# Rebalancing of the routing and tail work: token-count copy moved to ScalarE, expert-choice steps respaced, pad writes, stack loads and weight loads regrouped on the DMA queue

A Trainium2 kernel in raw Bass, reviewed for correctness before it was run.

## The reference

~~~python
import numpy as np
import jax
import jax.numpy as jnp
def _softmax(x, axis=-1):
    return jax.nn.softmax(x, axis=axis)
def _gelu(x):
    return jax.nn.gelu(x, approximate=True)
def _silu(x):
    return jax.nn.silu(x)
def _sigmoid(x):
    return jax.nn.sigmoid(x)
def _layernorm(x, axis=-1, eps=1e-05):
    m = jnp.mean(x, axis=axis, keepdims=True)
    v = jnp.var(x, axis=axis, keepdims=True)
    return (x - m) / jnp.sqrt(v + eps)
def _scatter_add(tgt, idx, src, axis=0):
    return tgt.at[idx].add(src)
def _segment_sum(src, seg, n):
    return jax.ops.segment_sum(src, seg, n)
kernel_name = 'mk_metaformer_d1_conv_nchw512_r4_e4b340'
def setup_inputs(seed: int=0):
    np.random.seed(seed)
    _w = jnp.asarray
    def _rec_inputs():
        import jax
        import jax.numpy as jnp
        _gk = jax.random.key(seed)
        x = 7.22e-05 + 1 * jax.random.normal(jax.random.fold_in(_gk, 1), (16, 128, 32, 32), jnp.float32)
        return x
    x = _rec_inputs()
    def _L0_conv_setup():
        import jax, jax.numpy as jnp
        import numpy as np
        NUM_HEADS = 8
        HEAD_SIZE = 16
        N_EMBED = 128
        key = jax.random.key(seed)
        ks = jax.random.split(key, 6)
        B, C, H, W = (16, N_EMBED, 32, 32)
        x = jax.random.normal(ks[0], (B, C, H, W), dtype=jnp.float32)
        s = 1.0 / np.sqrt(N_EMBED)
        Wq = jax.random.normal(ks[1], (NUM_HEADS, N_EMBED, HEAD_SIZE), dtype=jnp.float32) * s
        Wk = jax.random.normal(ks[2], (NUM_HEADS, N_EMBED, HEAD_SIZE), dtype=jnp.float32) * s
        Wv = jax.random.normal(ks[3], (NUM_HEADS, N_EMBED, HEAD_SIZE), dtype=jnp.float32) * s
        Wproj = jax.random.normal(ks[4], (NUM_HEADS * HEAD_SIZE, N_EMBED), dtype=jnp.float32) * s
        bproj = jax.random.normal(ks[5], (N_EMBED,), dtype=jnp.float32) * 0.01
        return {'x': x, 'Wq': Wq, 'Wk': Wk, 'Wv': Wv, 'Wproj': Wproj, 'bproj': bproj}
    _L0_conv_all = _L0_conv_setup()
    _L0_conv_in = {k: v for k, v in _L0_conv_all.items() if k in ('Wq', 'Wk', 'Wv', 'Wproj', 'bproj')}
    del _L0_conv_all
    def _L0_ffn_setup():
        import jax, jax.numpy as jnp
        import numpy as np
        MIN_EXPERT_CAPACITY = 4
        EPS = 1e-09
        CAPACITY_FACTOR = 2.0
        def cumsum_exclusive(t, axis):
            return jnp.cumsum(t, axis=axis) - t
        def safe_one_hot(idx, depth):
            return jax.nn.one_hot(idx, depth + 1)[..., :depth]
        def top2_gating(x, w_gating):
            b, n, d = x.shape
            e = w_gating.shape[-1]
            raw_gates = jax.nn.softmax(jnp.einsum('bnd,de->bne', x, w_gating), axis=-1)
            gate_1 = jnp.max(raw_gates, axis=-1)
            index_1 = jnp.argmax(raw_gates, axis=-1)
            mask_1 = jax.nn.one_hot(index_1, e, dtype=raw_gates.dtype)
            gates_without_top1 = raw_gates * (1.0 - mask_1)
            gate_2 = jnp.max(gates_without_top1, axis=-1)
            index_2 = jnp.argmax(gates_without_top1, axis=-1)
            mask_2 = jax.nn.one_hot(index_2, e, dtype=raw_gates.dtype)
            denom = gate_1 + gate_2 + EPS
            gate_1 = gate_1 / denom
            gate_2 = gate_2 / denom
            density_1 = jnp.mean(mask_1, axis=-2)
            density_1_proxy = jnp.mean(raw_gates, axis=-2)
            loss = jnp.mean(density_1_proxy * density_1) * float(e * e)
            capacity = max(min(n, int(n * 2 * CAPACITY_FACTOR / e)), MIN_EXPERT_CAPACITY)
            cap_f = float(capacity)
            pos1 = cumsum_exclusive(mask_1, axis=-2) * mask_1
            mask_1 = mask_1 * (pos1 < cap_f).astype(mask_1.dtype)
            mask_1_count = jnp.sum(mask_1, axis=-2, keepdims=True)
            mask_1_flat = jnp.sum(mask_1, axis=-1)
            pos1 = jnp.sum(pos1, axis=-1)
            gate_1 = gate_1 * mask_1_flat
            pos2 = (cumsum_exclusive(mask_2, axis=-2) + mask_1_count) * mask_2
            mask_2 = mask_2 * (pos2 < cap_f).astype(mask_2.dtype)
            mask_2_flat = jnp.sum(mask_2, axis=-1)
            pos2 = jnp.sum(pos2, axis=-1)
            gate_2 = gate_2 * mask_2_flat
            combine = gate_1[..., None, None] * mask_1_flat[..., None, None] * jax.nn.one_hot(index_1, e, dtype=x.dtype)[..., None] * safe_one_hot(pos1.astype(jnp.int32), capacity)[..., None, :] + gate_2[..., None, None] * mask_2_flat[..., None, None] * jax.nn.one_hot(index_2, e, dtype=x.dtype)[..., None] * safe_one_hot(pos2.astype(jnp.int32), capacity)[..., None, :]
            dispatch = (combine > 0).astype(combine.dtype)
            return (dispatch, combine, loss)
        key = jax.random.key(seed)
        k_x, k_g, k_w1, k_w2 = jax.random.split(key, 4)
        b, n, d, e, h = (2, 1024, 128, 16, 512)
        x = jax.random.normal(k_x, (b, n, d), dtype=jnp.float32)
        w_gating = jax.random.normal(k_g, (d, e), dtype=jnp.float32) / np.sqrt(d)
        w1 = jax.random.normal(k_w1, (e, d, h), dtype=jnp.float32) / np.sqrt(d)
        w2 = jax.random.normal(k_w2, (e, h, d), dtype=jnp.float32) / np.sqrt(h)
        return {'x': x, 'w_gating': w_gating, 'w1': w1, 'w2': w2}
    _L0_ffn_all = _L0_ffn_setup()
    _L0_ffn_in = {k: v for k, v in _L0_ffn_all.items() if k in ('w_gating', 'w1', 'w2')}
    del _L0_ffn_all
    return {'x': x, 'L0_conv_Wq': _L0_conv_in['Wq'], 'L0_conv_Wk': _L0_conv_in['Wk'], 'L0_conv_Wv': _L0_conv_in['Wv'], 'L0_conv_Wproj': _L0_conv_in['Wproj'], 'L0_conv_bproj': _L0_conv_in['bproj'], 'L0_ffn_w_gating': _L0_ffn_in['w_gating'], 'L0_ffn_w1': _L0_ffn_in['w1'], 'L0_ffn_w2': _L0_ffn_in['w2']}
def reference(x, L0_conv_Wq, L0_conv_Wk, L0_conv_Wv, L0_conv_Wproj, L0_conv_bproj, L0_ffn_w_gating, L0_ffn_w1, L0_ffn_w2):
    import jax
    import jax.numpy as jnp
    def _L0_conv_ref(x, Wq, Wk, Wv, Wproj, bproj):
        import jax, jax.numpy as jnp
        import numpy as np
        NUM_HEADS = 8
        HEAD_SIZE = 16
        N_EMBED = 128
        B, C, H, W = x.shape
        T = H * W
        xs = jnp.reshape(x, (B, T, C))
        q = jnp.einsum('btc,hcd->bhtd', xs, Wq)
        k = jnp.einsum('btc,hcd->bhtd', xs, Wk)
        v = jnp.einsum('btc,hcd->bhtd', xs, Wv)
        scale = 1.0 / jnp.sqrt(jnp.asarray(HEAD_SIZE, dtype=x.dtype))
        scores = jnp.einsum('bhtd,bhsd->bhts', q, k) * scale
        att = jax.nn.softmax(scores, axis=-1)
        out = jnp.einsum('bhts,bhsd->bhtd', att, v)
        out = jnp.transpose(out, (0, 2, 1, 3)).reshape(B, T, -1)
        out = out @ Wproj + bproj
        return jnp.reshape(out, (B, C, H, W))
    def _L0_ffn_ref(x, w_gating, w1, w2):
        import jax, jax.numpy as jnp
        import numpy as np
        MIN_EXPERT_CAPACITY = 4
        EPS = 1e-09
        CAPACITY_FACTOR = 2.0
        def cumsum_exclusive(t, axis):
            return jnp.cumsum(t, axis=axis) - t
        def safe_one_hot(idx, depth):
            return jax.nn.one_hot(idx, depth + 1)[..., :depth]
        def top2_gating(x, w_gating):
            b, n, d = x.shape
            e = w_gating.shape[-1]
            raw_gates = jax.nn.softmax(jnp.einsum('bnd,de->bne', x, w_gating), axis=-1)
            gate_1 = jnp.max(raw_gates, axis=-1)
            index_1 = jnp.argmax(raw_gates, axis=-1)
            mask_1 = jax.nn.one_hot(index_1, e, dtype=raw_gates.dtype)
            gates_without_top1 = raw_gates * (1.0 - mask_1)
            gate_2 = jnp.max(gates_without_top1, axis=-1)
            index_2 = jnp.argmax(gates_without_top1, axis=-1)
            mask_2 = jax.nn.one_hot(index_2, e, dtype=raw_gates.dtype)
            denom = gate_1 + gate_2 + EPS
            gate_1 = gate_1 / denom
            gate_2 = gate_2 / denom
            density_1 = jnp.mean(mask_1, axis=-2)
            density_1_proxy = jnp.mean(raw_gates, axis=-2)
            loss = jnp.mean(density_1_proxy * density_1) * float(e * e)
            capacity = max(min(n, int(n * 2 * CAPACITY_FACTOR / e)), MIN_EXPERT_CAPACITY)
            cap_f = float(capacity)
            pos1 = cumsum_exclusive(mask_1, axis=-2) * mask_1
            mask_1 = mask_1 * (pos1 < cap_f).astype(mask_1.dtype)
            mask_1_count = jnp.sum(mask_1, axis=-2, keepdims=True)
            mask_1_flat = jnp.sum(mask_1, axis=-1)
            pos1 = jnp.sum(pos1, axis=-1)
            gate_1 = gate_1 * mask_1_flat
            pos2 = (cumsum_exclusive(mask_2, axis=-2) + mask_1_count) * mask_2
            mask_2 = mask_2 * (pos2 < cap_f).astype(mask_2.dtype)
            mask_2_flat = jnp.sum(mask_2, axis=-1)
            pos2 = jnp.sum(pos2, axis=-1)
            gate_2 = gate_2 * mask_2_flat
            combine = gate_1[..., None, None] * mask_1_flat[..., None, None] * jax.nn.one_hot(index_1, e, dtype=x.dtype)[..., None] * safe_one_hot(pos1.astype(jnp.int32), capacity)[..., None, :] + gate_2[..., None, None] * mask_2_flat[..., None, None] * jax.nn.one_hot(index_2, e, dtype=x.dtype)[..., None] * safe_one_hot(pos2.astype(jnp.int32), capacity)[..., None, :]
            dispatch = (combine > 0).astype(combine.dtype)
            return (dispatch, combine, loss)
        dispatch, combine, loss = top2_gating(x, w_gating)
        expert_inputs = jnp.einsum('bnd,bnec->ebcd', x, dispatch)
        hidden = jax.nn.relu(jnp.einsum('ebcd,edh->ebch', expert_inputs, w1))
        expert_outputs = jnp.einsum('ebch,ehd->ebcd', hidden, w2)
        output = jnp.einsum('ebcd,bnec->bnd', expert_outputs, combine)
        return output
    def _gn(v, G=32, eps=1e-05):
        B_, C_, H_, W_ = v.shape
        g = v.reshape(B_, G, C_ // G, H_, W_)
        m = jnp.mean(g, axis=(2, 3, 4), keepdims=True)
        s = jnp.var(g, axis=(2, 3, 4), keepdims=True)
        return ((g - m) / jnp.sqrt(s + eps)).reshape(v.shape)
    def _ln_c(v, eps=1e-06):
        m = jnp.mean(v, axis=1, keepdims=True)
        s = jnp.var(v, axis=1, keepdims=True)
        return (v - m) / jnp.sqrt(s + eps)
    def _ln_t(v, eps=1e-05):
        m = jnp.mean(v, axis=-1, keepdims=True)
        s = jnp.var(v, axis=-1, keepdims=True)
        return (v - m) / jnp.sqrt(s + eps)
    def _to_tokens(v):
        B_, C_, H_, W_ = v.shape
        return v.reshape(B_, C_, H_ * W_).transpose(0, 2, 1)
    def _from_tokens(t, like):
        B_, C_, H_, W_ = like.shape
        return t.transpose(0, 2, 1).reshape(B_, C_, H_, W_)
    x = x + _L0_conv_ref(_ln_c(x), L0_conv_Wq, L0_conv_Wk, L0_conv_Wv, L0_conv_Wproj, L0_conv_bproj)
    t = _to_tokens(x)
    t = t + _L0_ffn_ref(_ln_t(t), L0_ffn_w_gating, L0_ffn_w1, L0_ffn_w2)
    x = _from_tokens(t, x)
    return x
_drawn_inputs = setup_inputs
def setup_inputs(seed=0):
    import zlib
    import numpy as np
    out = dict(_drawn_inputs(seed))
    spreads = {}
    factors = {'L0_conv_bproj': 5.471}
    for name, (base, spread) in spreads.items():
        noise = np.random.default_rng([zlib.crc32(name.encode()), seed]).standard_normal(out[name].shape)
        drawn = base * np.exp(spread * noise) if base else spread * noise
        out[name] = jnp.asarray(drawn.astype(out[name].dtype))
    for name, factor in factors.items():
        out[name] = (out[name] * factor).astype(out[name].dtype)
    return out
~~~

## The kernel before

This version passed the check below.

Parts that the change does not touch are left out, as marked.

~~~python
from contextlib import ExitStack
import concourse.bass as bass
from concourse import mybir
FP32 = mybir.dt.float32
BF16 = mybir.dt.bfloat16
I32 = mybir.dt.int32
ALU = mybir.AluOpType
ACT = mybir.ActivationFunctionType
AX = mybir.AxisListType
P = 128
B, C, T = 16, 128, 1024
H, D = 8, 16
HG = 4
G = H // HG
TB = T // P
HALF = T // 2
SCALE = 1.0 / float(D) ** 0.5
LN1_EPS, LN2_EPS = 1e-6, 1e-5
STAGES = G * 2
UNITS = TB * HG
SLOTS = STAGES * UNITS
LEAD = 44
MSLOT = 25
RING = 3
PRING = 16
ALL_STAGES = B * STAGES
BUSY = (3, 4, 5, 6, 7, 20, 21, 22, 23)
WEIGH_AT = [(0, None)] * UNITS
# ... lines 29 to 31 left out
Q_PART = (0, 0, 1, 1, 0, 2)
K_PART = (0, 1, 0, 1, 2, 0)
STACK = 16 * len(Q_PART)
MPARTS = 2
MROWS = MPARTS * HG
E = 16
HID = 512
HC = HID // P
CAP = T * 2 * 2 // E
GATE_EPS = 1e-9
REG = B * T + P
ROWW = C + 4
SKIP = 1 << 20
BLOCKS = 2 * B * T // P + E
XR = 8
WR = 4
WLEAD = 2
TAB_STEPS = 15
ROUTE_A, ROUTE_B = 23, 30
# ... lines 51 to 60 left out
def metaformer(nc, x, wq, wk, wv, wproj, bproj, wgate, w1, w2, out):
    ctx = ExitStack()
    with ctx:
        def sb(name, shape, dt=FP32):
            return ctx.enter_context(nc.sbuf_tensor("sb_" + name, shape, dt))
        def sem(name):
            return ctx.enter_context(nc.semaphore(name))
        x_v = x.rearrange("b c h w -> b c (h w)")
        out_v = out.rearrange("b c h w -> b c (h w)")
        sorted_rows = nc.dram_tensor("sorted_rows", (E * REG + P, ROWW), FP32, kind="Internal").ap()
        expert_out = nc.dram_tensor("expert_out", (2 * B * T, C), FP32, kind="Internal").ap()
        table_dram = nc.dram_tensor("table_dram", (2, 3 * P), I32, kind="Internal").ap()
# ... lines 73 to 162 left out
        banks = ctx.enter_context(nc.psum_tensor("banks", [P, 8, HALF], FP32))
# ... lines 164 to 212 left out
        masks_ready = sem("masks_ready")
        cs_psum = sem("cs_psum")
        cs_taken = sem("cs_taken")
        route_b = sem("route_b")
        routed_parts = sem("routed_parts")
        dest_next = sem("dest_next")
        routed = sem("routed")
        scattered = sem("scattered")
        pads_ready = sem("pads_ready")
        pads_written = sem("pads_written")
        tab_steps = sem("tab_steps")
        tab_out = sem("tab_out")
# ... lines 225 to 243 left out
        gp_passed = sem("gp_passed")
        sp_passed = sem("sp_passed")
        dve_passed = sem("dve_passed")
        SETUP = 21
        SETUP_IDENT, SETUP_WP = 2, 3
        KEY_ROWS = G * (1 + MPARTS)
        WEIGHTS = (2 + 1 + H + 1 + 1) * 16
        END_BLOCKS = BLOCKS - 1
        block = ctx.enter_context(nc.Block())
        @block.sync
        def _(sp):
            def load_x(b):
                wait_apart(sp, sp_passed, xt_psum, 2 * b)
                sp.dma_start(x_in[:, :], x_v[b] if isinstance(b, int) else x_v[bass.ds(b, 1)].rearrange(
                    "a c t -> (a c) t")).then_inc(x_loaded, 16)
            def load_res(b):
                wait_apart(sp, sp_passed, x1_stored, 16 * b)
                wait_apart(sp, sp_passed, lg_psum, b)
                wait_apart(sp, sp_passed, tt_psum, 2 * b)
                sp.dma_start(res[:, :], x_v[b] if isinstance(b, int) else x_v[bass.ds(b, 1)].rearrange(
                    "a c t -> (a c) t")).then_inc(res_loaded, 16)
            def stack(b, g):
                wait_apart(sp, sp_passed, qk_parts, 20 * (b + 1))
                wait_apart(sp, sp_passed, scores_ready, SLOTS * (b - 1) + 2 * UNITS * (g + 1))
                for o, part in ((0, Q_PART), (1, K_PART)):
                    for r, level in enumerate(part):
                        sp.dma_start(stacks[16 * r:16 * r + 16, o, g, :, :],
                                     parts[64 * g:64 * g + 64, o, level, :]).then_inc(stacked[g], 16)
            def load_m(b, s):
                g, half = s % STAGES // 2, s % 2
                wait_apart(sp, sp_passed, m_copied, STAGES * b + s + 1)
                sp.dma_start(qs[STACK:STACK + MROWS, g, :, half * HALF:(half + 1) * HALF],
                             m_row[STACK:STACK + MROWS, :].unsqueeze(1).to_broadcast([MROWS, HG, HALF])).then_inc(
                    m_loaded, 16)
            def store_x1(b):
                wait_apart(sp, sp_passed, x1_ready, 2 * (b + 1))
                dst = x1_all[:, b, :] if isinstance(b, int) else x1_all[:, bass.ds(b, 1), :].rearrange(
                    "p a t -> p (a t)")
                sp.dma_start(dst, x1[:, :]).then_inc(x1_stored, 16)
            sp.dma_start(x_in[:, :], x_v[0]).then_inc(x_loaded, 16)
            for o, w in ((0, wq), (1, wk)):
                sp.dma_start(wq_in[:, o], w.rearrange("h c d -> c h d")).then_inc(weights_in, 16)
            sp.dma_start(wv_sb[:, :, :], wv.rearrange("h c d -> c h d")).then_inc(weights_in, 16)
            sp.dma_start(bias[:, :], bproj.rearrange("(a c) -> a c", a=1).to_broadcast([P, C])).then_inc(weights_in, 16)
# ... lines 288 to 295 left out
            def batch(b, first, last):
# ... lines 297 to 299 left out
                load_m(b, 1)
                if not last:
                    wait_apart(sp, sp_passed, xt_psum, 2 * (b + 2))
                    if not (isinstance(b, int) and b + 2 >= B):
                        load_x(b + 2)
                load_m(b, 2)
                if not last:
                    stack(b + 1, 0)
                load_res(b)
                load_m(b, 3)
                if not last:
                    load_m(b, 4)
            batch(0, True, False)
            with sp.Fori(1, B - 2) as b:
                batch(b, False, False)
            batch(B - 2, False, False)
            batch(B - 1, False, True)
            sp.wait_ge(pv_done, 32 * B)
            sp.dma_start(w1_all, w1.rearrange("e d h -> d e h")).then_inc(w1_loaded, 16)
            sp.dma_start(w2_all, w2.rearrange("e (c p) d -> p e c d", p=P)).then_inc(w2_loaded, 16)
            store_x1(B - 1)
            sp.wait_ge(setup, SETUP)
            sp.dma_start(sorted_rows[E * REG:E * REG + P, :], pad_row[:, :]).then_inc(pads_written, 16)
            sp.wait_ge(pads_ready, 1)
            for e in range(E):
                row = sp.value_load(pad_place[0:1, e:e + 1], min_val=0, max_val=E * REG)
                sp.dma_start(sorted_rows[bass.ds(row, P), :], pad_row[:, :]).then_inc(pads_written, 16)
            sp.wait_ge(tab_steps, TAB_STEPS)
            for n in range(2):
                sp.dma_start(table_dram[n].rearrange("(p c) -> p c", p=P), blk_i[:, n, :]).then_inc(tab_out, 16)
            sp.wait_ge(tab_out, 32)
            sp.dma_start(table[:, :, :], table_dram.rearrange("(o n) b -> o n b", o=1)).then_inc(tab_in, 16)
            sp.wait_ge(tab_in, 16)
            sp.wait_ge(scattered, 256 * B)
            sp.wait_ge(pads_written, 16 * (E + 1))
            sp.wait_ge(pj_psum, 2 * B)
            def load_block(r, s):
                i = XR * r + s
                row = sp.value_load(table[0:1, 1, i:i + 1] if isinstance(i, int) else table[0:1, 1, bass.ds(i, 1)],
                                    min_val=0, max_val=E * REG)
                wait_apart(sp, sp_passed, y_scaled, i - XR + 1)
                wait_apart(sp, sp_passed, dest_copied, i - XR + 1)
                sp.dma_start(blk_in[:, s, :], sorted_rows[bass.ds(row, P), :]).then_inc(blk_loaded[s], 16)
            for s in range(XR):
                load_block(0, s)
            with sp.Fori(1, BLOCKS // XR) as r:
                for s in range(XR):
                    load_block(r, s)
            for s in range(WR):
                sp.wait_ge(y_stored[s], 16 * (BLOCKS // WR))
            def load_y(r, s):
                b = 2 * r + s
                wait_apart(sp, sp_passed, yt_psum, 2 * (b - 1))
                for k in range(2):
                    sp.dma_start(y_in[:, s, k], expert_out[bass.ds(k * B * T + b * T, T), :].rearrange(
                        "(j p) d -> p j d", p=P)).then_inc(y_loaded[s], 16)
            def store_out(r, s):
                b = 2 * r + s
                wait_apart(sp, sp_passed, out_ready, 2 * (b + 1))
                sp.dma_start(out_v[bass.ds(b, 1)].rearrange("a c t -> (a c) t"), o_buf[:, s, :]).then_inc(
                    out_stored[s], 16)
            load_y(0, 0)
# ... lines 362 to 371 left out
        def _(gp):
# ... lines 373 to 394 left out
            step(nc.gpsimd.memset(ones_e[:, :], 1.0))
            step(nc.gpsimd.memset(pad_row[:, :], 0.0))
            gp.wait_ge(setup, n)
            step(nc.gpsimd.memset(pad_row[:, C:C + 1].bitcast(I32), SKIP))
            at_i = 0
            gp.wait_ge(setup, n)
            for pattern, start, cm, num in (
                ([[0, TB], [-1, E]], E, 0, TB * E), ([[REG, E]], 0, 0, E),
                ([[P, TB], [B * T, 2]], 0, 1, TB * 2), ([[0, 1]], 0, 1, 1), ([[1, 3]], 0, 3, 3),
            ):
# ... lines 405 to 422 left out
            def split_qk(b, i):
# ... lines 424 to 430 left out
                wait_apart(gp, gp_passed, qk_copied, 4 * b + i + 1)
                nc.gpsimd.tensor_scalar(parts[:, o, 0, cols], f, 1.0, 0.0, ALU.mult, ALU.add).then_inc(qk_parts, 1)
                for level in (1, 2):
                    wait_apart(gp, gp_passed, qk_parts, done + 2 * level - 1)
                    nc.gpsimd.tensor_tensor(out=f, in0=f, in1=parts[:, o, level - 1, cols],
                                            op=ALU.subtract).then_inc(qk_parts, 1)
                    wait_apart(gp, gp_passed, qk_parts, done + 2 * level)
                    nc.gpsimd.tensor_scalar(parts[:, o, level, cols], f, 1.0, 0.0,
                                            ALU.mult, ALU.add).then_inc(qk_parts, 1)
            def place_v(b, g):
                wait_apart(gp, gp_passed, v_copied, 2 * (b + 1))
# ... lines 442 to 449 left out
            def normalise_tokens(b):
                ln_factors(b, 1, LN2_EPS, ln2_stats, ln2_scale)
                wait_apart(gp, gp_passed, scattered, 256 * b)
                for j in range(TB):
                    nc.gpsimd.tensor_scalar(rows[:, 0, j, 0:C], tok[:, j, :], neg_mean[:, 1, j:j + 1],
# ... lines 455 to 464 left out
            def place_rows(b):
# ... lines 466 to 473 left out
                m1, m2, m2s = (masks[:, :, i, :] for i in range(3))
                wait_apart(gp, gp_passed, cs_taken, b + 1)
                wait_apart(gp, gp_passed, route_a, ROUTE_A * (b + 1))
                step(nc.gpsimd.tensor_tensor(out=tmp[:, :, :], in0=before[:, :, 0, :], in1=m1, op=ALU.mult))
# ... lines 478 to 488 left out
                after()
                wait_apart(gp, gp_passed, scattered, 256 * b)
                for k in range(2):
                    step(nc.gpsimd.tensor_scalar(small[:, 8 + k, :], small[:, 8 + k, :], float(CAP), None, ALU.is_lt))
# ... lines 493 to 512 left out
                nc.gpsimd.tensor_scalar(dest_f[:, :, :], dest_f[:, :, :], float(T), None,
                                        ALU.add).then_inc(dest_next, 1)
                nc.gpsimd.tensor_copy(place[:, :, :], small[:, 8:10, :]).then_inc(routed, 1)
                wait_apart(gp, gp_passed, dest_next, b + 1)
                assert count[0] == ROUTE_B, count
            def scatter(b, k):
                wait_apart(gp, gp_passed, routed, b + 1)
                wait_apart(gp, gp_passed, rows_copied, 2 * (b + 1))
                for j in range(TB):
                    nc.gpsimd.indirect_dma_start(
                        out=sorted_rows[:, :], out_offset=bass.IndirectOffsetOnAxis(ap=place[:, k, j:j + 1], axis=0),
                        in_=rows[:, k, j, :], in_offset=None).then_inc(scattered, 16)
            gp.wait_ge(weights_in, WEIGHTS)
            normalise_x(0)
# ... lines 527 to 569 left out
            def scatter_y(r, s):
                wait_apart(gp, gp_passed, y_scaled, XR * r + s + 1)
                wait_apart(gp, gp_passed, dest_copied, XR * r + s + 1)
                nc.gpsimd.indirect_dma_start(
                    out=expert_out[:, :], out_offset=bass.IndirectOffsetOnAxis(ap=blk_dest[:, s % WR:s % WR + 1], axis=0),
                    in_=blk_y[:, s % WR, :], in_offset=None, bounds_check=2 * B * T - 1,
                    oob_is_err=False).then_inc(y_stored[s % WR], 16)
# ... lines 577 to 580 left out
        def _(act):
            def exp_unit(b, u):
                wait(act, scores_ready, SLOTS * b + u + 1)
                if u % 4 == 0:
                    wait(act, pv_done, 32 * b + (u - PRING) // 4 + 1)
                nc.scalar.activation(probs[:, u % PRING, :], ps_score[:, u % RING, :], ACT.Exp,
                                     scale=SCALE).then_inc(exp_done, 1)
            def copy_xt(b, half):
                wait(act, xt_psum, 2 * b + half + 1)
                wait(act, v_psum, 2 * b)
                nc.scalar.activation(xt[:, 4 * half:4 * half + 4, :],
                                     misc[:, :].rearrange("p (j c) -> p j c", j=4), ACT.Copy).then_inc(xt_copied, 1)
            def copy_qk(b, i):
                wait(act, qk_psum, 4 * b + i + 1)
                wait(act, qk_parts, 20 * b + 5 * (i - 1))
                nc.scalar.activation(qk_f[:, i % 2, :], misc[:, :], ACT.Copy).then_inc(qk_copied, 1)
            def copy_v(b, half):
                wait(act, v_psum, 2 * b + half + 1)
                wait(act, v_placed, 2 * b)
                nc.scalar.activation(v_st[:, 4 * half:4 * half + 4, :, :].rearrange("p j h d -> p j (h d)"),
                                     misc[:, :].rearrange("p (j n) -> p j n", j=4), ACT.Copy).then_inc(v_copied, 1)
            def copy_m(b, s):
                k = STAGES * b + s
                wait(act, m_psum, k + 1)
                wait(act, m_loaded, 16 * k)
                nc.scalar.activation(m_row[STACK:STACK + MROWS, :], misc[STACK:STACK + MROWS, :],
                                     ACT.Copy).then_inc(m_copied, 1)
            def copy_tokens(b, half):
                wait(act, tt_psum, 2 * b + half + 1)
                wait(act, rows_normed, TB * b)
                nc.scalar.activation(tok[:, 4 * half:4 * half + 4, :],
                                     misc[:, :].rearrange("p (j c) -> p j c", j=4), ACT.Copy).then_inc(tok_copied, 1)
            def gate_exponentials(b):
                wait(act, gate_shifted, b + 1)
                nc.scalar.activation(tmp[:, :, :], gat[:, :, :], ACT.Exp).then_inc(gate_exp, 1)
            def copy_rows(b, half):
                wait(act, rows_normed, TB * (b + 1))
                wait(act, scattered, 256 * b)
                js = slice(4 * half, 4 * half + 4)
                nc.scalar.activation(rows[:, 1, js, 0:C], rows[:, 0, js, 0:C], ACT.Copy).then_inc(rows_copied, 1)
            copy_xt(0, 0)
            copy_xt(0, 1)
            for i in range(4):
                copy_qk(0, i)
            copy_v(0, 0)
            copy_v(0, 1)
            copy_m(0, 0)
            def batch(b, first, last):
                for u in range(SLOTS):
                    exp_unit(b, u)
                    if not last:
                        if u == 2:
                            copy_xt(b + 1, 0)
                        if u == 6:
                            copy_xt(b + 1, 1)
                        if u == 29:
                            copy_qk(b + 1, 0)
                        if u == 40:
                            copy_qk(b + 1, 1)
                        if u == 44:
                            copy_qk(b + 1, 2)
                        if u == 48:
                            copy_qk(b + 1, 3)
                        if u == 51:
                            copy_v(b + 1, 0)
                        if u == 55:
                            copy_v(b + 1, 1)
                    if not first:
                        if u == 33:
                            copy_tokens(b - 1, 0)
                        if u == 37:
                            copy_tokens(b - 1, 1)
                        if u == 64:
                            gate_exponentials(b - 1)
                        if u in (72, 76):
                            copy_rows(b - 1, (u - 72) // 4)
                    if u % UNITS == MSLOT + 1 and not (last and u > 96):
                        copy_m(b, u // UNITS + 1)
            batch(0, True, False)
            with act.Fori(1, B - 1) as b:
                batch(b, False, False)
            batch(B - 1, False, True)
            copy_tokens(B - 1, 0)
            copy_tokens(B - 1, 1)
            gate_exponentials(B - 1)
            copy_rows(B - 1, 0)
            copy_rows(B - 1, 1)
            def copy_block(r, s):
                i = XR * r + s
                wait(act, blk_tr, i + 1)
                wait(act, hid_psum, i - 1)
                nc.scalar.activation(blk_xt[:, s % 2, :], ps_xt[:, s % 2, 0:P], ACT.Copy).then_inc(blk_tr_copied, 1)
            def block_relu(r, s):
                i = XR * r + s
                wait(act, hid_psum, i + 1)
                wait(act, y_psum, i - 1)
                nc.scalar.activation(hid[:, s % 2, :], ps_h[:, s % 2, :], ACT.Relu).then_inc(hid_done, 1)
            copy_block(0, 0)
            for s in range(XR):
                copy_block(0, s + 1)
                block_relu(0, s)
            with act.Fori(1, BLOCKS // XR - 1) as r:
                for s in range(XR):
                    copy_block(r, s + 1)
                    block_relu(r, s)
            for s in range(XR):
# ... lines 687 to 690 left out
        def _(dve):
            def take_max(b, m):
                s, u = m // UNITS, m % UNITS
                wait(dve, max_ready, SLOTS * b + m + 1)
                nc.vector.tensor_reduce(out=m_red[:, s % 2, u:u + 1], in_=ps_max[:, m % SLOTS % RING, :], axis=AX.X,
                                        op=ALU.max).then_inc(max_taken, 1)
            def row_maxima(b, s):
                k = STAGES * b + s
                wait(dve, max_taken, UNITS * (k + 1))
                wait(dve, m_split, 3 * (k - 1))
                nc.vector.tensor_reduce(out=m_neg[:, s % 2, :],
# ... lines 702 to 750 left out
            def choose(b):
# ... lines 752 to 759 left out
                wait(dve, ln2_scale, 3 * (b + 1))
                nc.vector.tensor_tensor(out=gat[:, :, :], in0=misc[:, 0:TB * E].rearrange("p (j e) -> p j e", j=TB),
                                        in1=wide(rstd[:, 1, :]), op=ALU.mult).then_inc(lg_taken, 1)
                wait(dve, lg_taken, b + 1)
# ... lines 764 to 817 left out
                step(nc.vector.tensor_tensor(out=m2s[:, :, 0], in0=m2[:, :, 0], in1=small[:, 6, :], op=ALU.subtract))
                yield
                after()
                step(nc.vector.tensor_tensor(out=m2s[:, :, 1], in0=m2[:, :, 1], in1=small[:, 6, :], op=ALU.add))
                yield
                after()
                nc.vector.tensor_copy(masks_b[:, :, :], masks[:, :, :, :].rearrange(
                    "p j m e -> p j (m e)")).then_inc(masks_ready, 1)
                step(nc.vector.tensor_tensor(out=small[:, 7, :], in0=small[:, 3, :], in1=small[:, 4, :], op=ALU.add))
                yield
                after()
                step(nc.vector.tensor_scalar(small[:, 7, :], small[:, 7, :], GATE_EPS, None, ALU.add))
                yield
                after()
                step(nc.vector.reciprocal(small[:, 7, :], small[:, 7, :]))
                yield
                after()
                assert count[0] == ROUTE_A, count
            def copy_counts(b):
                wait(dve, cs_psum, b + 1)
                wait(dve, routed, b)
                nc.vector.tensor_copy(counts[:, :], misc[:, 0:TB * 3 * E + 3 * E]).then_inc(cs_taken, 1)
            for j in range(TB):
                norm_stats(0, 0, xt_copied, ln1_stats, j)
            norm_means(0, 0, ln1_stats)
            dve.wait_ge(setup, SETUP)
            at_i = 0
            for dst, num in ((e_rev[:, :, :].rearrange("p j e -> p (j e)"), TB * E), (reg_base[:, :], E),
                             (dest_f[:, :, :].rearrange("p j k -> p (j k)"), TB * 2), (part_no[:, :], 1),
                             (blk_no[:, :], 3)):
                nc.vector.tensor_copy(dst, iota_i[:, at_i:at_i + num]).then_inc(setup_v, 1)
                at_i += num
            nc.vector.tensor_copy(base[:, :], iota_i[:, TB * E:TB * E + E]).then_inc(setup_v, 1)
            dve.wait_ge(weights_in, WEIGHTS)
            for o in range(2):
                nc.vector.tensor_copy(wq_r[:, o, :].rearrange("c (g d h) -> c g d h", g=G, d=D),
                                      wq_in[:, o].rearrange("c (g h) d -> c g d h", g=G)).then_inc(setup_v, 1)
            dve.wait_ge(wg_mean, 1)
            nc.vector.tensor_tensor(out=wg_c[:, :], in0=misc[:, 0:E], in1=wg_sb[:, :],
                                    op=ALU.subtract).then_inc(setup_v, 1)
            dve.wait_ge(setup_v, 9)
            nc.vector.tensor_scalar(wg_c[:, :], wg_c[:, :], -1.0, None, ALU.mult).then_inc(setup_v, 1)
            for i in range(4):
# ... lines 861 to 863 left out
                dve.wait_ge(qk_copied, i + 1)
                nc.vector.tensor_copy(parts[:, o, 0, cols], f).then_inc(qk_parts, 1)
                for level in (1, 2):
                    dve.wait_ge(qk_parts, 5 * i + 2 * level - 1)
                    nc.vector.tensor_tensor(out=f, in0=f, in1=parts[:, o, level - 1, cols],
                                            op=ALU.subtract).then_inc(qk_parts, 1)
                    dve.wait_ge(qk_parts, 5 * i + 2 * level)
                    nc.vector.tensor_copy(parts[:, o, level, cols], f).then_inc(qk_parts, 1)
            for m in range(LEAD):
                take_max(0, m)
                if m == UNITS:
                    row_maxima(0, 0)
                if 0 < m - UNITS < 4:
                    split_m(0, 0, m - UNITS - 1)
            def batch(b, first, last):
                for u in range(SLOTS):
                    m = u + LEAD
                    if not (last and m >= SLOTS):
                        take_max(b, m)
                    if m % UNITS == 0 and not (last and m > SLOTS):
                        row_maxima(b, m // UNITS - 1)
                    if 0 < m % UNITS < 4 and not (last and m > SLOTS + 4):
                        split_m(b, m // UNITS - 1, m % UNITS - 1)
                    if 4 <= u % UNITS < 8 and not (first and u < UNITS):
                        divide(b, u // UNITS - 1, u % UNITS - 4)
                    if not last:
                        if 8 <= u < 16:
                            norm_stats(b + 1, 0, xt_copied, ln1_stats, u - 8)
                        if u == 17:
                            norm_means(b + 1, 0, ln1_stats)
                    if not first:
                        if u == 14:
                            add_residual(b - 1, 0)
                        if u == 18:
                            add_residual(b - 1, 1)
                        if 40 <= u < 48:
                            norm_stats(b - 1, 1, tok_copied, ln2_stats, u - 40)
                        if u == 48:
                            norm_means(b - 1, 1, ln2_stats)
                        if u == 61:
                            choose(b - 1)
                        if u == 66:
                            choice = choose_experts(b - 1)
                        if u >= 66 and u % UNITS not in BUSY:
                            next(choice, None)
                        if u == 99:
                            copy_counts(b - 1)
            batch(0, True, False)
            with dve.Fori(1, B - 1) as b:
                batch(b, False, False)
            batch(B - 1, False, True)
            for step in range(4):
                divide(B, -1, step)
            add_residual(B - 1, 0)
            add_residual(B - 1, 1)
            for j in range(TB):
                norm_stats(B - 1, 1, tok_copied, ln2_stats, j)
            norm_means(B - 1, 1, ln2_stats)
            choose(B - 1)
            for _ in choose_experts(B - 1):
                pass
            copy_counts(B - 1)
            dve.wait_ge(routed, B)
            nc.vector.tensor_scalar(pad_place[:, :], base[:, :], part_no[:, 0:1], None, ALU.add).then_inc(pads_ready, 1)
            tabs = 0
            def tab(inst):
                nonlocal tabs
                tabs += 1
                inst.then_inc(tab_steps, 1)
                dve.wait_ge(tab_steps, tabs)
            rows_n, blocks_n, ends = (blk_f[:, i, 0:E] for i in range(3))
            le = blk_f[:, 3, :].rearrange("p (c e) -> p c e", c=3)
            lb = blk_f[:, 4, :].rearrange("p (c e) -> p c e", c=3)
            e_of, before_of, row_of = (blk_f[:, 5, 3 * i:3 * i + 3] for i in range(3))
            def three(t):
                return t.unsqueeze(1).to_broadcast([P, 3, E])
            tab(nc.vector.tensor_tensor(out=rows_n, in0=base[:, :], in1=reg_base[:, :], op=ALU.subtract))
            tab(nc.vector.tensor_scalar(blk_n[:, :], rows_n, float(P - 1), None, ALU.add))
            tab(nc.vector.tensor_single_scalar(blk_n[:, :], blk_n[:, :], 7, op=ALU.logical_shift_right))
            tab(nc.vector.tensor_copy(blocks_n, blk_n[:, :]))
# ... lines 944 to 951 left out
            tab(nc.vector.tensor_scalar(row_of, row_of, float(P), None, ALU.mult))
            tab(nc.vector.tensor_scalar(before_of, e_of, float(REG), None, ALU.mult))
            tab(nc.vector.tensor_tensor(out=row_of, in0=row_of, in1=before_of, op=ALU.add))
            tab(nc.vector.tensor_scalar(blk_i[:, 1, :], row_of, float(E * REG), None, ALU.min))
            tab(nc.vector.tensor_scalar(blk_i[:, 0, :], e_of, float(E - 1), None, ALU.min))
            assert tabs == TAB_STEPS, tabs
# ... lines 958 to 962 left out
            def experts_of(i):
                dve.reg_load(e_regs, table[0:1, 0, i:i + XR] if isinstance(i, int) else table[0:1, 0, bass.ds(i, XR)])
                return [dve.snap(reg, min_val=0, max_val=E - 1) for reg in e_regs]
            def copy_weights(i, s, e):
                wait(dve, hid_psum, i - WR + 1)
                nc.vector.tensor_copy(w1_blk[:, s % WR, :], w1_all[:, bass.ds(e, 1), :].rearrange(
                    "p a h -> p (a h)")).then_inc(w1_copied, 1)
                wait(dve, y_psum, i - WR + 1)
                nc.vector.tensor_copy(w2_blk[:, s % WR, :], w2_all[:, bass.ds(e, 1), :, :].rearrange(
                    "p a c d -> p (a c d)")).then_inc(w2_copied, 1)
            def scale_y(r, s):
# ... lines 974 to 1023 left out
        def _(pe):
# ... lines 1025 to 1110 left out
            def logits(b):
                misc_free(lg_taken, b + 1)
                for j in range(TB):
                    last = nc.tensor.matmul(misc[:, j * E:(j + 1) * E], x1[:, j * P:(j + 1) * P], wg_c[:, :],
                                            start=True, stop=True)
                last.then_inc(lg_psum, 1)
            def count_tokens(b):
                w = 3 * E
                misc_free(cs_taken, b + 1)
                wait(pe, masks_ready, b + 1)
                nc.tensor.matmul(misc[:, 0:TB * w], tri_b[:, :], masks_b[:, :, :], start=True, stop=False)
                for d in range(1, TB):
                    nc.tensor.matmul(misc[:, d * w:TB * w], ones_b[:, :], masks_b[:, 0:TB - d, :], start=False,
                                     stop=(d == TB - 1))
                for j in range(TB):
                    last = nc.tensor.matmul(misc[:, TB * w:(TB + 1) * w], ones_b[:, :], masks_b[:, j, :],
                                            start=(j == 0), stop=(j == TB - 1))
                last.then_inc(cs_psum, 1)
            pe.wait_ge(setup, SETUP_IDENT)
            transpose_x(0, 0)
# ... lines 1131 to 1133 left out
            misc_free(setup_v, 10)
            nc.tensor.matmul(misc[:, 0:E], mean_m[:, :], wg_sb[:, :], start=True, stop=True).then_inc(wg_mean, 1)
            for i in range(4):
                project_qk(0, i)
# ... lines 1138 to 1144 left out
            def batch(b, first, last):
                freed[0] = (m_copied, STAGES * b + 1)
                for u in range(SLOTS):
                    if u % 2 == 0:
                        if not (last and u + LEAD >= SLOTS):
                            max_unit(b, u + LEAD)
                        score_unit(b, u)
                    else:
                        score_unit(b, u)
                        if not (last and u + LEAD >= SLOTS):
                            max_unit(b, u + LEAD)
                    n, part = WEIGH_AT[u % UNITS]
                    if part is not None and not (first and u // UNITS * 8 + n < 0):
                        weigh(b, u // UNITS * 8 + n, part)
                    if not last:
                        if u == 1:
# ... lines 1161 to 1168 left out
                            project_qk(b + 1, 2)
                        if u == 47:
                            project_qk(b + 1, 3)
                        if u == 50:
                            project_v(b + 1, 0)
                        if u == 54:
                            project_v(b + 1, 1)
                    if not first:
                        if u == 13:
                            project_out(b - 1, 0)
                        if u == 17:
                            project_out(b - 1, 1)
                        if u == 32:
                            transpose_tokens(b - 1, 0)
                        if u == 36:
                            transpose_tokens(b - 1, 1)
                        if u == 60:
                            logits(b - 1)
                        if u == 97:
                            count_tokens(b - 1)
                    if u % UNITS == MSLOT and not (last and u > 96):
                        rows_of_maxima(b, u // UNITS + 1)
            batch(0, True, False)
            nc.disable_value_cache = True
            with pe.Fori(1, B - 1) as b:
                batch(b, False, False)
            nc.disable_value_cache = False
            batch(B - 1, False, True)
            weigh(B, -1, 0)
            weigh(B, -1, 1)
            project_out(B - 1, 0)
            project_out(B - 1, 1)
            transpose_tokens(B - 1, 0)
            transpose_tokens(B - 1, 1)
            logits(B - 1)
            count_tokens(B - 1)
            def transpose_block(r, s):
# ... lines 1206 to 1226 left out
            def block_steps(r, s, first, last):
# ... lines 1228 to 1230 left out
                if not first:
                    outputs(XR * r + s - 1, s - 1)
            pe.wait_ge(cs_taken, B)
            transpose_block(0, 0)
            for s in range(XR):
# ... lines 1236 to 1257 left out
_INS = ['x', 'L0_conv_Wq', 'L0_conv_Wk', 'L0_conv_Wv', 'L0_conv_Wproj', 'L0_conv_bproj', 'L0_ffn_w_gating',
        'L0_ffn_w1', 'L0_ffn_w2']
_OUTS = [((16, 128, 32, 32), 'float32')]
def kernel(**inputs):
# ... lines 1262 to 1267 left out
    for name in _INS:
        a = _np.ascontiguousarray(inputs[name])
        arrays[f"in_{name}_dram"] = a
        args.append(nc.dram_tensor(f"in_{name}_dram", a.shape, _mybir.dt.from_np(a.dtype), kind="ExternalInput").ap())
    for i, (shape, dtype) in enumerate(_OUTS):
        dt = _mybir.dt.from_np(_np.dtype(dtype))
        args.append(nc.dram_tensor(f"out_{i}_dram", shape, dt, kind="ExternalOutput").ap())
# ... lines 1275 to 1279 left out
~~~

## The change

The change takes load off VectorE by letting ScalarE evacuate the token counts from PSUM, and by leaving one slot in four free of routing steps. `count_tokens` and `copy_counts` move to later slots to match. On the sync queue, Q stacks may start before K is split, and the large weight loads wait for the earlier scatters. Pad rows are written in two halves with one multi-register load each, so the block table goes out between them.

~~~diff
--- before.py
+++ after.py
@@ -262,11 +262,11 @@
                 wait_apart(sp, sp_passed, tt_psum, 2 * b)
                 sp.dma_start(res[:, :], x_v[b] if isinstance(b, int) else x_v[bass.ds(b, 1)].rearrange(
                     "a c t -> (a c) t")).then_inc(res_loaded, 16)
             def stack(b, g):
-                wait_apart(sp, sp_passed, qk_parts, 20 * (b + 1))
                 wait_apart(sp, sp_passed, scores_ready, SLOTS * (b - 1) + 2 * UNITS * (g + 1))
                 for o, part in ((0, Q_PART), (1, K_PART)):
+                    wait_apart(sp, sp_passed, qk_parts, 20 * b + 10 * (o + 1))
                     for r, level in enumerate(part):
                         sp.dma_start(stacks[16 * r:16 * r + 16, o, g, :, :],
                                      parts[64 * g:64 * g + 64, o, level, :]).then_inc(stacked[g], 16)
             def load_m(b, s):
@@ -314,20 +314,26 @@
                 batch(b, False, False)
             batch(B - 2, False, False)
             batch(B - 1, False, True)
             sp.wait_ge(pv_done, 32 * B)
+            sp.wait_ge(scattered, 256 * (B - 1))
             sp.dma_start(w1_all, w1.rearrange("e d h -> d e h")).then_inc(w1_loaded, 16)
             sp.dma_start(w2_all, w2.rearrange("e (c p) d -> p e c d", p=P)).then_inc(w2_loaded, 16)
             store_x1(B - 1)
             sp.wait_ge(setup, SETUP)
             sp.dma_start(sorted_rows[E * REG:E * REG + P, :], pad_row[:, :]).then_inc(pads_written, 16)
+            pad_regs = [sp.alloc_register(f"pad{e}") for e in range(E // 2)]
+            def pad_half(half):
+                sp.reg_load(pad_regs, pad_place[0:1, half * E // 2:(half + 1) * E // 2])
+                for reg in pad_regs:
+                    row = sp.snap(reg, min_val=0, max_val=E * REG)
+                    sp.dma_start(sorted_rows[bass.ds(row, P), :], pad_row[:, :]).then_inc(pads_written, 16)
             sp.wait_ge(pads_ready, 1)
-            for e in range(E):
-                row = sp.value_load(pad_place[0:1, e:e + 1], min_val=0, max_val=E * REG)
-                sp.dma_start(sorted_rows[bass.ds(row, P), :], pad_row[:, :]).then_inc(pads_written, 16)
+            pad_half(0)
             sp.wait_ge(tab_steps, TAB_STEPS)
             for n in range(2):
                 sp.dma_start(table_dram[n].rearrange("(p c) -> p c", p=P), blk_i[:, n, :]).then_inc(tab_out, 16)
+            pad_half(1)
             sp.wait_ge(tab_out, 32)
             sp.dma_start(table[:, :, :], table_dram.rearrange("(o n) b -> o n b", o=1)).then_inc(tab_in, 16)
             sp.wait_ge(tab_in, 16)
             sp.wait_ge(scattered, 256 * B)
@@ -617,8 +623,12 @@
                 wait(act, rows_normed, TB * (b + 1))
                 wait(act, scattered, 256 * b)
                 js = slice(4 * half, 4 * half + 4)
                 nc.scalar.activation(rows[:, 1, js, 0:C], rows[:, 0, js, 0:C], ACT.Copy).then_inc(rows_copied, 1)
+            def copy_counts(b):
+                wait(act, cs_psum, b + 1)
+                wait(act, routed, b)
+                nc.scalar.activation(counts[:, :], misc[:, 0:TB * 3 * E + 3 * E], ACT.Copy).then_inc(cs_taken, 1)
             copy_xt(0, 0)
             copy_xt(0, 1)
             for i in range(4):
                 copy_qk(0, i)
@@ -653,8 +663,10 @@
                         if u == 64:
                             gate_exponentials(b - 1)
                         if u in (72, 76):
                             copy_rows(b - 1, (u - 72) // 4)
+                        if u == 106:
+                            copy_counts(b - 1)
                     if u % UNITS == MSLOT + 1 and not (last and u > 96):
                         copy_m(b, u // UNITS + 1)
             batch(0, True, False)
             with act.Fori(1, B - 1) as b:
@@ -664,8 +676,9 @@
             copy_tokens(B - 1, 1)
             gate_exponentials(B - 1)
             copy_rows(B - 1, 0)
             copy_rows(B - 1, 1)
+            copy_counts(B - 1)
             def copy_block(r, s):
                 i = XR * r + s
                 wait(act, blk_tr, i + 1)
                 wait(act, hid_psum, i - 1)
@@ -832,12 +845,8 @@
                 step(nc.vector.reciprocal(small[:, 7, :], small[:, 7, :]))
                 yield
                 after()
                 assert count[0] == ROUTE_A, count
-            def copy_counts(b):
-                wait(dve, cs_psum, b + 1)
-                wait(dve, routed, b)
-                nc.vector.tensor_copy(counts[:, :], misc[:, 0:TB * 3 * E + 3 * E]).then_inc(cs_taken, 1)
             for j in range(TB):
                 norm_stats(0, 0, xt_copied, ln1_stats, j)
             norm_means(0, 0, ln1_stats)
             dve.wait_ge(setup, SETUP)
@@ -903,12 +912,10 @@
                         if u == 61:
                             choose(b - 1)
                         if u == 66:
                             choice = choose_experts(b - 1)
-                        if u >= 66 and u % UNITS not in BUSY:
+                        if u >= 66 and u % 4 != 2 and u % UNITS not in BUSY:
                             next(choice, None)
-                        if u == 99:
-                            copy_counts(b - 1)
             batch(0, True, False)
             with dve.Fori(1, B - 1) as b:
                 batch(b, False, False)
             batch(B - 1, False, True)
@@ -921,9 +928,8 @@
             norm_means(B - 1, 1, ln2_stats)
             choose(B - 1)
             for _ in choose_experts(B - 1):
                 pass
-            copy_counts(B - 1)
             dve.wait_ge(routed, B)
             nc.vector.tensor_scalar(pad_place[:, :], base[:, :], part_no[:, 0:1], None, ALU.add).then_inc(pads_ready, 1)
             tabs = 0
             def tab(inst):
@@ -1183,9 +1189,9 @@
                         if u == 36:
                             transpose_tokens(b - 1, 1)
                         if u == 60:
                             logits(b - 1)
-                        if u == 97:
+                        if u == 105:
                             count_tokens(b - 1)
                     if u % UNITS == MSLOT and not (last and u > 96):
                         rows_of_maxima(b, u // UNITS + 1)
             batch(0, True, False)
~~~

## The check

The check is the build for the chip, then a run in the instruction-level simulator with its race detector on. The run must end, and the outputs must be finite and agree with the reference within bounds. The ways it can end:

A. it passes
B. a data race: two accesses to the same memory (SBUF, PSUM or DRAM) that nothing orders, a PSUM bank conflict among them
C. a semaphore race: a wait that different increments can meet, or an increment or clear that is not ordered with a wait and can change what the wait sees
D. deadlock or hang: instructions wait on each other for ever, whether the build finds the cycle, the simulator stops, or the run times out
E. NaN or inf turns up in an output or on the way
F. wrong values: finite, but they differ from the reference by more than the check allows
G. a read of memory that was never written or still holds another tile's data, or an access out of bounds
H. the build refuses the kernel: no space, an operand or instruction that the hardware rules do not allow, or a check of the builder such as low-precision accumulation
I. the chip stops the program with an error

## The review, before the run

**Slot order between PE and DVE (least trusted).** In every middle batch, DVE slot `u` begins with `take_max(b, u + LEAD)`. That call waits for `max_ready >= SLOTS*b + m + 1`, which PE raises in its own slot `u`. PE now runs `count_tokens(b - 1)` in slot 105, after that slot's `max_unit`, and there does `wait(pe, masks_ready, b + 1)`. DVE must therefore issue the `masks_b` copy in slot 105 or earlier. In slot 106 it would wait for a `max_unit` that sits behind PE's blocked wait.

Allowed `next(choice)` slots under the old rule:
- 66, 72–83, 88–95 and 96–98 are allowed.
- The 21st call falls at 95 and the 23rd at 97.

Allowed slots under the new rule (`u % 4 != 2`, and not in `BUSY`):
- 72, 73, 75, 76, 77, 79, 80, 81, 83 make 9 calls.
- 88, 89, 91, 92, 93, 95 bring the total to 15.
- 96 and 97 bring it to 17.
- 98 is excluded by the modulus and 99–103 by `BUSY`.
- 104 and 105 bring it to 19; the 20th call is at 107 and the 21st at 108.

`ROUTE_A` is 23. Three counted steps come at or after the `masks_b` copy: the sum, the epsilon add and the reciprocal. So 20 steps precede or accompany earlier calls. All five visible steps are each followed by `yield`, even the two independent `m2s` writes. With one step per call throughout, the copy is in call 20 or 21, which was slot 94 or 95 and is now slot 107 or 108.

PE would then hold at 105 while DVE holds at 106 in `take_max`, so neither moves. ScalarE's `exp_unit(b, 106)` starves behind them. This first happens in batch 1. The last batch would escape, since it skips `take_max` from slot 84. The change survives only if the hidden part puts the copy in call 19 or earlier.

**Generator completion.** There are 32 calls left per batch against about 24 needed, so no routing step is dropped.

**`misc` bank.** PE uses it at 89 (maxima), 105 (counts) and 121 (maxima), chained by `misc_free`. ScalarE now raises `cs_taken`, once per batch, and PE waits for it before the next write. In the last batch the next user is after the loop. Safe.

**`counts`.** ScalarE waits `routed >= b` before overwriting, exactly as DVE did. The copy covers 432 fp32 columns, which fits the bank. The `Copy` function is already used there beside `Exp`.

**Waits that DVE lost.** The overwrite of `masks_b` was ordered after `cs_psum` by DVE's own `copy_counts`. It is now ordered through later `max_ready` values, or through `lg_psum` in the tail, since PE finishes in order. The removed `routed` wait covered only the batch before the one needed, so the reuse of `masks`, `small` and `tmp` cannot have rested on it.

**`stack`.** The split waits are `20*b + 10` and `20*b + 20`. ScalarE already uses 10 as a boundary in `copy_qk(b, 3)`. This is right if pieces 0 and 1 are Q, which `Q` at `o = 0` suggests. The `scores_ready` wait still precedes every write to `stacks`.

**Weight loads.** `scattered >= 256*(B-1)` is met by the scatters of batches 0 to 14. None of those needs anything SP issues after this wait. No cycle.

**Pad rows.** Two halves of 8 give 16 writes, plus the spare block, matching `16 * (E + 1)`. `snap` makes the register reuse safe, and DVE already uses `reg_load` with eight registers. A few more registers on SP and ScalarE are a small build risk.

**Numerics.** Values are unchanged: the counts are small integers copied in fp32.

Chances: A 38%, B 4%, C 1%, D 51%, E 0.5%, F 1%, G 0.5%, H 3.5%, I 0.5%.

Forecast: D

## The result

The version deadlocked.

~~~text
DeadlockException: Deadlock detected!
simulate(): machine quiescent with 39 timeline(s) still parked — deadlock:
  core 0 I-10947: parked on DeviceAcquire { device: Engine { engine: PE, component: WAIT_STAGE }, role: OTHER, parts: DeviceParts { mask: 65535, mode: 0 } }
  core 0 I-1202: parked on SemWait { wait: SyncWait { sync_type: semaphore, id: 148, ant_name: Some("cs_taken"), wait_mode: sem_ge_reg, wait_value: None, wait_reg: Some("Pool_Pool___fori_1003_i_snap_1006") }, receive_overhead_ns: 8 }
  core 0 I-248: parked on SemWait { wait: SyncWait { sync_type: semaphore, id: 125, ant_name: Some("m_copied"), wait_mode: sem_ge_reg, wait_value: None, wait_reg: Some("SP_tmp_245") }, receive_overhead_ns: 0 }
  core 0 I-2757: parked on SemWait { wait: SyncWait { sync_type: semaphore, id: 127, ant_name: Some("scores_ready"), wait_mode: sem_ge_reg, wait_value: None, wait_reg: Some("Activation_tmp_2754") }, receive_overhead_ns: 8 }
  core 0 I-2759: parked on DeviceAcquire { device: Engine { engine: Activation, component: WAIT_STAGE }, role: OTHER, parts: DeviceParts { mask: 65535, mode: 0 } }
  core 0 I-4652: parked on SemWait { wait: SyncWait { sync_type: semaphore, id: 120, ant_name: Some("max_ready"), wait_mode: sem_ge_reg, wait_value: None, wait_reg: Some("DVE_tmp_4649") }, receive_overhead_ns: 7 }
  core 0 I-4654: parked on DeviceAcquire { device: Engine { engine: DVE, component: WAIT_STAGE }, role: OTHER, parts: DeviceParts { mask: 65535, mode: 0 } }
  core 0 I-8779: parked on DeviceAcquire { device: Engine { engine: PE, component: WAIT_STAGE }, role: OTHER, parts: DeviceParts { mask: 65535, mode: 0 } }
  core 0 I-8779: parked on SemWait { wait: SyncWait { sync_type: semaphore, id: 146, ant_name: Some("masks_ready"), wait_mode: sem_ge_reg, wait_value: None, wait_reg: Some("PE_PE___fori_6828_i_snap_6831") }, receive_overhead_ns: 29 }
  core 0 I-8780: parked on DeviceAcquire { device: Engine { engine: PE, component: WAIT_STAGE }, role: OTHER, parts: DeviceParts { mask: 65535, mode: 0 } }
  core 0 I-8781: parked on DeviceAcquire { device: Engine { engine: PE, component: WAIT_STAGE }, role: OTHER, parts: DeviceParts { mask: 65535, mode: 0 } }
  core 0 I-8782: parked on DeviceAcquire { device: Engine { engine: PE, component: WAIT_STAGE }, role: OTHER, parts: DeviceParts { mask: 65535, mode: 0 } }
  core 0 I-8783: parked on DeviceAcquire { device: Engine { engine: PE, component: WAIT_STAGE }, role: OTHER, parts: DeviceParts { mask: 65535, mode: 0 } }
[cut]
~~~

## The repair

A later version passed the same check. Against the failing version:

~~~diff
--- before.py
+++ after.py
@@ -907,19 +907,19 @@
                             add_residual(b - 1, 1)
                         if 40 <= u < 48:
                             norm_stats(b - 1, 1, tok_copied, ln2_stats, u - 40)
                         if u == 48:
                             norm_means(b - 1, 1, ln2_stats)
                         if u == 61:
                             choose(b - 1)
                         if u == 66:
                             choice = choose_experts(b - 1)
-                        if u >= 66 and u % 4 != 2 and u % UNITS not in BUSY:
+                        if u >= 66 and u % 5 and u % UNITS not in BUSY:
                             next(choice, None)
             batch(0, True, False)
             with dve.Fori(1, B - 1) as b:
                 batch(b, False, False)
             batch(B - 1, False, True)
             for step in range(4):
                 divide(B, -1, step)
             add_residual(B - 1, 0)
             add_residual(B - 1, 1)
~~~

## Why

**Code order on PE.** In a middle batch, slot 105 is odd. PE issues `score_unit(b, 105)`, then `max_unit(b, 149)`, then `count_tokens(b - 1)`, which holds `wait(pe, masks_ready, b + 1)`. Only after that comes slot 106, with `max_unit(b, 150)` and `score_unit(b, 106)`.

**Code order on DVE.** In a middle batch every slot begins with `take_max(b, m)`, where `m = u + LEAD`, and the `next(choice, None)` call comes later in the slot. The `masks_b` copy that raises `masks_ready` runs inside one of those calls.

**Where the calls fall.** The failing rule is `u >= 66 and u % 4 != 2 and u % UNITS not in BUSY`.
- Slots 72 to 83 give 9 calls.
- Slots 88 to 95 bring the total to 15.
- Slots 96 and 97 bring it to 17.
- Slots 104 and 105 bring it to 19.
- Call 20 is at 107 and call 21 at 108.

The 23 counted steps of `ROUTE_A` end with the sum, the epsilon add and the reciprocal. The sum follows the copy with no yield between them. With one step per call, the copy is in call 20 or 21, slot 107 or 108.

**The cycle.** PE waits in slot 105 for `masks_ready`. DVE must pass slot 106 before it can raise it. There `take_max(b, 150)` waits for `max_ready`, which PE raises only in its own slot 106. Neither can move.

The tool shows this pair: I-8779 parked on `masks_ready` and I-4652 on `max_ready`. The `masks_ready` wait uses a register of PE's loop, so it is the wait in the loop and not one of those issued after it.

The other parked engines follow from it. ScalarE waits on `scores_ready`, as `exp_unit(b, 106)` would. Its `copy_counts` in slot 106 stands behind that wait, so GpSimd waits on `cs_taken`. `copy_m` in slot 122 also stands behind it, which fits SP waiting on `m_copied`.

**The repair.** One line changes: `u % 4 != 2` becomes `u % 5`. Slot 66 is allowed again, giving 1 call. Slots 72 to 83 bring the total to 11, 88 to 95 to 17, and 96 to 98 to 20; slot 104 makes 21. Slot 105 is skipped. So 21 calls are issued before DVE's slot 106, against 19.

This cures the order, because the copy is now issued before the wait that closed the cycle. If the copy is in call 21, no spare call remains before the limit.

**What has nothing to do with it.** The repair keeps `copy_counts` on ScalarE, `count_tokens` at 105, the split `stack` waits, the `scattered` wait before the weight loads and the two pad halves. The version holding them passed. The move to 105 gave room rather than took it: at 97 the failing rule would have issued 17 calls.

**What is not settled.** The failing run needs the copy in call 20 or later, and the passing repair needs it in call 21 or earlier. The two runs leave those two calls and do not choose between them. The message does not print the loop count. Batch 1 follows from counting, since it is the first trip with this code and every trip has the same order.

## On a chip

The chip would hang as well: PE and DVE each stand in program order before the instruction that would release the other, and no timing can undo that. This rests on the code and on the Trainium skill's page "Debugging Trainium Hangs", which names an unsatisfiable set of semaphore waits as a cause of kernel hangs. The run on a chip itself is not shown.

## The review in hindsight

The review was right and named the exact cycle. The deciding step was to list the allowed slots under the new rule and to set the result against PE's wait: "104 and 105 bring it to 19; the 20th call is at 107 and the 21st at 108." It then saw that DVE's slot 106 opens with a `take_max` that PE cannot serve. It also predicted that ScalarE would starve at `exp_unit(b, 106)`, and the parked `scores_ready` wait fits that.

The forecast was held at 51% because lines 764 to 817 are left out, and steps saved there by missing yields would have brought the copy to call 19. The printed code could not close that. The old version's pass only puts the copy at call 23 or earlier, since the 23rd call stood in slot 97 beside the old `count_tokens`. The doubt was stated as the one condition for survival, which is a fair use of the evidence.

The parts it called safe (`misc`, `counts`, the split `stack` waits, the weight loads, the pad halves) are unchanged in the later version that passed. No real flaw stands out.

## What to carry to other kernels

When work is spread over numbered slots on in-order engines, thinning the slots of a producer moves its last steps later. Count the call that raises the semaphore under the new rule, and compare its slot with the slot in which the consumer waits. If both engines also exchange data in every slot, the producer must signal before its first wait on something the consumer issues after its own wait. Moving the consumer later by a few slots does not show that the room is enough; count the calls again.
